# A change to a kernel

A Trainium2 kernel in Tile. Each change is traced through the code before it is run; then its result is given, and at the end why.

## The inputs

From the reference program:

~~~python
kernel_name = 'mk_gps_d2_gnn_r16_e8e491'
~~~

The reference program's inputs, by name, type and shape:

~~~text
x: float32 [625, 512]
src: int32 [10000]
dst: int32 [10000]
edge_type_2: int32 [10000]
L0_gnn_basis1: float32 [30, 512, 512]
L0_gnn_att1: float32 [2, 30]
L0_gnn_gate_w1: float32 [2, 512, 1]
L0_gnn_root1: float32 [512, 512]
L0_gnn_bias1: float32 [512]
L0_gnn_basis2: float32 [30, 512, 512]
L0_gnn_att2: float32 [2, 30]
L0_gnn_gate_w2: float32 [2, 512, 1]
L0_gnn_root2: float32 [512, 512]
L0_gnn_bias2: float32 [512]
L0_mix_kqv_w: float32 [512, 1536]
L0_mix_kqv_b: float32 [1536]
L0_mix_proj_w: float32 [512, 512]
L0_mix_proj_b: float32 [512]
L0_mix_n1_g: float32 [512]
L0_mix_n1_b: float32 [512]
L0_mix_n2_g: float32 [512]
L0_mix_n2_b: float32 [512]
L0_mix_mlp_w1: float32 [512, 512]
L0_mix_mlp_b1: float32 [512]
L0_mix_mlp_w2: float32 [512, 512]
L0_mix_mlp_b2: float32 [512]
L0_mix_w: float32 [256, 512]
L0_ffn_router_w: float32 [64, 512]
L0_ffn_w1: float32 [128, 512]
L0_ffn_b1: float32 [128]
L0_ffn_w2: float32 [512, 128]
L0_ffn_b2: float32 [512]
L1_gnn_norm1_g: float32 [512]
L1_gnn_norm1_b: float32 [512]
L1_gnn_norm2_g: float32 [512]
L1_gnn_norm2_b: float32 [512]
L1_gnn_W_conv: float32 [512, 512]
L1_gnn_b_conv: float32 [512]
L1_gnn_Wq: float32 [512, 512]
L1_gnn_Wk: float32 [512, 512]
L1_gnn_Wv: float32 [512, 512]
L1_gnn_Wo: float32 [512, 512]
L1_gnn_proj: float32 [256, 64]
L1_mix_w_qkv: float32 [1536, 512]
L1_mix_w_proj: float32 [512, 512]
L1_mix_b_proj: float32 [512]
L1_ffn_Wg: float32 [512, 8]
L1_ffn_bg: float32 [8]
L1_ffn_W1: float32 [8, 512, 2048]
L1_ffn_b1: float32 [8, 2048]
L1_ffn_W2: float32 [8, 2048, 512]
L1_ffn_b2: float32 [8, 512]
~~~

## The kernel

This version passes the check below. Parts that the changes do not touch are left out, as marked.

~~~python
from contextlib import ExitStack
import numpy as np
import concourse.bass as bass
import concourse.tile as tile
from concourse import mybir
from concourse.bass import ds
from concourse._compat import with_exitstack
F32 = mybir.dt.float32
F32R = mybir.dt.float32r
F16 = mybir.dt.float16
BF16 = mybir.dt.bfloat16
I32 = mybir.dt.int32
U32 = mybir.dt.uint32
AF = mybir.ActivationFunctionType
OP = mybir.AluOpType
AX = mybir.AxisListType
PSUM = bass.MemoryType.PSUM
N, D = 625, 512
TP, NT = 125, 5
FC, FW = 4, 628
HALF = 314
E = 10000
EP, ET = 125, 80
NB, NR = 30, 2
CAPT = 9
NKEY = 2 * NT
NS = NKEY * CAPT
OD1, OD2 = 320, 352
BLK = 8
@with_exitstack
def gps_kernel(ctx: ExitStack, tc: tile.TileContext, I: dict, out: bass.AP, dbg=None):
    nc = tc.nc
    V, S, G, T, Q = nc.vector, nc.scalar, nc.gpsimd, nc.tensor, nc.sync
    def dump(name, ap):
        if dbg is not None:
            dbg(tc, name, ap)
    cp = ctx.enter_context(tc.tile_pool(name="cp", bufs=1))
    big = ctx.enter_context(tc.tile_pool(name="big", bufs=1))
    sm = ctx.enter_context(tc.tile_pool(name="sm", bufs=2))
    dram = ctx.enter_context(tc.tile_pool(name="dram", bufs=1, space=bass.MemoryType.DRAM))
    top = ExitStack()
    bp_ = []
    NF, NW, NBAS = 8, 8, 6
    def ftile(name, dt=F32):
        return big.tile([128, 2576], dt, tag="F", name=name, bufs=NF)
    def fm(t):
        return t[:, : FC * FW].rearrange("p (c n) -> p c n", c=FC)
    def tm(t):
        return t[:TP, : NT * D].rearrange("p (t d) -> p t d", t=NT)
    def wtile(name, dt=F32):
        return big.tile([128, 2048], dt, tag="W", name=name, bufs=NW)
    def w4(t):
        return t.rearrange("p (c o) -> p c o", c=FC)
    def f32(ap):
        return ap.bitcast(F32)
    jp = cp.tile([128, 128], I32, name="jp")
    G.iota(jp, pattern=[[1, 128]], base=0, channel_multiplier=-1)
    ident = cp.tile([128, 128], F32, name="ident")
    V.tensor_scalar(ident, jp, 0.0, None, op0=OP.is_equal)
    tri = cp.tile([128, 128], BF16, name="tri")
    V.tensor_scalar(tri, jp, 0.0, None, op0=OP.is_gt)
    onesb = cp.tile([128, 128], BF16, name="onesb")
    V.memset(onesb, 1.0)
    ones_r = cp.tile([128, 128], F32R, name="ones_r")
    V.memset(f32(ones_r), 1.0)
    eps5, eps3 = 1e-5, 1e-3
    def colbias(name, n=FC):
        t = cp.tile([128, n], F32, name="c_" + name)
        Q.dma_start(t, I[name])
        return t
    def rowbias(name, tag="rb", src=None, bufs=1):
        a = I[name] if src is None else src
        t = sm.tile([128, D], F32, name="r_" + name, tag=tag, bufs=bufs)
        Q.dma_start(t[:TP], bass.AP(tensor=a.tensor, offset=a.offset, ap=[[0, TP], [1, D]]))
        return t[:TP]
    def split_w(raw, name, lo_eng=None):
        hi = wtile(name + "_hi", F32R)
        lo = wtile(name + "_lo", F32R)
        S.copy(hi, raw)
        (lo_eng or G).tensor_tensor(lo, raw, f32(hi), op=OP.subtract)
        return w4(hi), w4(lo)
    def load_w(src, name, scale=None, lo_eng=None):
        raw = wtile(name + "_raw")
        Q.dma_start(w4(raw), src.rearrange("(c p) o -> p c o", p=128))
        if scale is None:
            return split_w(raw, name, lo_eng)
        hi = wtile(name + "_hi", F32R)
        lo = wtile(name + "_lo", F32R)
        for c in range(FC):
            S.activation(w4(hi)[:, c], w4(raw)[:, c], AF.Copy, scale=scale[:, c : c + 1])
            V.scalar_tensor_tensor(w4(lo)[:, c], w4(raw)[:, c], scale[:, c : c + 1],
                                   f32(w4(hi)[:, c]), op0=OP.mult, op1=OP.subtract)
        return w4(hi), w4(lo)
    def rsqrt(var, eps, p, n):
        r = sm.tile([p, 4, n], F32, name="rsq", tag="rsq")
        ve, vh, y, t = (r[:, k] for k in range(4))
        V.tensor_scalar_add(ve, var, eps)
        V.tensor_single_scalar(t.bitcast(I32), ve.bitcast(I32), 1, op=OP.arith_shift_right)
        V.tensor_scalar(y.bitcast(I32), t.bitcast(I32), -1.0, float(0x5F3759DF), op0=OP.mult, op1=OP.add)
        V.tensor_scalar_mul(vh, ve, -0.5)
        for _ in range(3):
            V.tensor_tensor(t, y, y, op=OP.mult)
            V.tensor_tensor(t, t, vh, op=OP.mult)
            V.scalar_tensor_tensor(y, t, 1.5, y, op0=OP.add, op1=OP.mult)
        return y
    def layernorm(src, eps, dst):
        mv = sm.tile([TP, NT, 2], F32, name="ln_mv", tag="ln_mv")
        for t in range(NT):
            st = sm.tile([TP, 6], F32, name="ln_st", tag="ln_st")
            V.bn_stats(st, src[:, t])
            V.bn_aggr(mv[:, t], st)
        rs = rsqrt(mv[:, :, 1], eps, TP, NT)
        for t in range(NT):
            V.tensor_scalar(dst[:, t], src[:, t], mv[:, t, 0:1], rs[:, t : t + 1],
                            op0=OP.subtract, op1=OP.mult)
    def pad(t):
        V.memset(f32(t)[:, :, N:FW], 0.0)
    L = ExitStack()
    bp_.append(top.enter_context(tc.tile_pool(name="bas", bufs=1)))
    pp = L.enter_context(tc.tile_pool(name="pp", bufs=1, space=PSUM))
    def ps2(name):
        return pp.tile([128, 2, 512], F32, tag="mm", name=name, bufs=2)
    def ps1(name):
        return pp.tile([128, 512], F32, tag="b", name=name, bufs=3)
    def to_fm(src, name, full=None, split=True):
        if split:
            hi, lo = fm(ftile(name + "_hi", F32R)), fm(ftile(name + "_lo", F32R))
            pad(hi)
            pad(lo)
        if full is not None:
            pad(full)
        for t in range(NT):
# ... lines 133 to 136 left out
            if split:
                S.copy(hi[:, :, sl], ps[:, :, :TP])
                V.tensor_tensor(lo[:, :, sl], ps[:, :, :TP], f32(hi[:, :, sl]), op=OP.subtract)
            if full is not None:
                V.tensor_copy(full[:, :, sl], ps[:, :, :TP])
        return (hi, lo) if split else None
    def mm_fm(ps, pairs, m, first=True, last=True):
        n = len(pairs)
        for i, ((wh, wl), (xh, xl)) in enumerate(pairs):
            for c in range(FC):
                wm = slice(128 * m, 128 * m + 128)
                seq = [(wh, xh), (wh, xl), (wl, xh)]
                for j, (w, x) in enumerate(seq):
                    for h in range(2):
                        T.matmul(ps[:, h, :HALF], w[:, c, wm], x[:, c, HALF * h : HALF * h + HALF],
                                 start=first and i == 0 and c == 0 and j == 0,
                                 stop=last and i == n - 1 and c == FC - 1 and j == 2)
    def mm_tm(ps, pairs, t, ncols=512):
        n = len(pairs)
        for i, ((xh, xl), (wh, wl)) in enumerate(pairs):
            for c in range(FC):
                sl = slice(TP * t, TP * t + TP)
                seq = [(xh, wh), (xh, wl), (xl, wh)]
                for j, (x, w) in enumerate(seq):
                    T.matmul(ps, x[:, c, sl], w[:, c, :ncols], start=i == 0 and c == 0 and j == 0,
                             stop=i == n - 1 and c == FC - 1 and j == 2)
    def v2(ps):
        return ps[:, :, :HALF]
    def h2(ap):
        return ap.rearrange("p (h n) -> p h n", h=2)
# ... lines 167 to 170 left out
    for nm in ("src", "dst", "edge_type_2"):
        ti = sm.tile([EP, ET], I32, name="ei_" + nm, tag="ei", bufs=1)
        Q.dma_start(ti, I[nm].rearrange("(p t) -> p t", p=EP))
        tf = cp.tile([EP, ET], F32, name="ef_" + nm)
        V.tensor_copy(tf, ti)
        edges[nm] = tf
    bias1 = colbias("L0_gnn_bias1")
    n1g, n1b = colbias("L0_mix_n1_g"), colbias("L0_mix_n1_b")
# ... lines 179 to 187 left out
    for ly in (1, 2):
        a = I[f"L0_gnn_att{ly}"]
        t = cp.tile([128, NR, NB], F32, name=f"att{ly}")
        Q.dma_start(t, bass.AP(tensor=a.tensor, offset=a.offset, ap=[[0, 128], [NB, NR], [1, NB]]))
        b = cp.tile([120, 144], F32, name=f"attbd{ly}")
        V.memset(b, 0.0)
        for r in range(NR):
            for ic in range(4):
                k = 16 + r * 64 + ic * 16
                Q.dma_start(b[ic * NB : ic * NB + NB, k : k + 1], a[r].rearrange("(b o) -> b o", o=1))
        att[ly] = (t, b)
    xn_t = ftile("xn")
    xn = tm(xn_t)
    layernorm(tm(x_sb), eps5, xn)
    dump("xn", xn)
    AT = [cp.tile([128, NT, FW], F32R, name=f"AT{r}") for r in range(NR)]
    def build_adjacency():
        base = ftile("adj")
        off = [ET * NKEY]
        def carve(p, shape, dt, at=None):
            n = -(-int(np.prod(shape)) * (4 if dt in (F32, I32) else 2) // 4)
            o = off[0] if at is None else at
            if at is None:
                off[0] += n
            t = base[:p, o : o + n]
            t = t if dt == F32 else t.bitcast(dt)
            if len(shape) == 2:
                t = t.rearrange("p (a b) -> p a b", b=shape[1])
            return t
        srcf, dstf, tyf = edges["src"], edges["dst"], edges["edge_type_2"]
        for r in range(NR):
            V.memset(f32(AT[r])[:, :, N:FW], 0.0)
        io10 = carve(128, [NKEY], F32)
        G.iota(io10, pattern=[[1, NKEY]], base=0, channel_multiplier=0,
               allow_small_or_imprecise_dtypes=True)
        ioS = carve(128, [NS], F16)
        G.iota(ioS, pattern=[[1, NS]], base=0, channel_multiplier=0,
               allow_small_or_imprecise_dtypes=True)
        io128 = carve(128, [128], F16)
        G.iota(io128, pattern=[[1, 128]], base=0, channel_multiplier=0,
               allow_small_or_imprecise_dtypes=True)
        it = carve(EP, [ET], F32)
        V.tensor_scalar(it, srcf, float(TP), None, op0=OP.is_ge)
        for k in range(2, NT):
            V.scalar_tensor_tensor(it, srcf, float(TP * k), it, op0=OP.is_ge, op1=OP.add)
        il1 = carve(EP, [ET], F32)
        V.scalar_tensor_tensor(il1, it, -float(TP), srcf, op0=OP.mult, op1=OP.add)
        V.tensor_scalar_add(il1, il1, 1.0)
        j1 = carve(EP, [ET], F32)
        V.tensor_scalar_add(j1, dstf, 1.0)
        key = carve(EP, [ET], F32)
        V.scalar_tensor_tensor(key, tyf, float(NT), it, op0=OP.mult, op1=OP.add)
        oh = carve(EP, [ET, NKEY], BF16)
        V.tensor_tensor(oh, key.rearrange("p (t o) -> p t o", o=1).broadcast_to([EP, ET, NKEY]),
                        io10[:EP].rearrange("p (o k) -> p o k", o=1).broadcast_to([EP, ET, NKEY]),
                        op=OP.is_equal)
        pt = ps1("ab_tot")
        for k in range(NKEY):
            T.matmul(pt[:ET, k : k + 1], oh[:, :, k], onesb[:EP, 0:1], start=True, stop=True)
        totb = carve(ET, [NKEY], BF16)
        V.tensor_copy(totb, pt[:ET, :NKEY])
        pv = carve(ET, [ET, NKEY], BF16)
        V.tensor_tensor(pv, tri[:ET, :ET].rearrange("p (t o) -> p t o", o=1).broadcast_to([ET, ET, NKEY]),
                        totb.rearrange("p (o k) -> p o k", o=1).broadcast_to([ET, ET, NKEY]),
                        op=OP.mult)
        rk = ps2("ab_rank")
        hw = ET * NKEY // 2
        ohf = oh.rearrange("p t k -> p (t k)")
        pvf = pv.rearrange("p t k -> p (t k)")
        for h in range(2):
            T.matmul(rk[:EP, h, :hw], tri[:EP, :EP], ohf[:, hw * h : hw * h + hw], start=True, stop=False)
            T.matmul(rk[:EP, h, :hw], onesb[:ET, :EP], pvf[:, hw * h : hw * h + hw], start=False, stop=True)
        prod = carve(EP, [ET, NKEY], F32, at=0)
        pf = prod.rearrange("p t k -> p (t k)")
        V.tensor_tensor(pf.rearrange("p (h n) -> p h n", h=2), rk[:EP, :, :hw],
                        ohf.rearrange("p (h n) -> p h n", h=2), op=OP.mult)
        pos = carve(EP, [ET], F32)
        V.tensor_reduce(pos, prod, axis=AX.X, op=OP.add)
        pc = ps1("ab_cnt")
        T.matmul(pc[:, :NKEY], onesb[:ET, :], totb, start=True, stop=True)
        cm = carve(128, [1], F32)
        V.tensor_reduce(cm, pc[:, :NKEY], axis=AX.X, op=OP.max)
        flag = cp.tile([128, 1], I32, name="flag")
        V.tensor_copy(flag, cm)
        posi = carve(EP, [ET], I32)
        V.tensor_copy(posi, pos)
        V.tensor_single_scalar(posi, posi, 7, op=OP.arith_shift_right)
        hi = carve(EP, [ET], F32)
        V.tensor_copy(hi, posi)
        slo = carve(EP, [ET], F32)
        V.scalar_tensor_tensor(slo, hi, -128.0, pos, op0=OP.mult, op1=OP.add)
        shi = carve(EP, [ET], F32)
        V.scalar_tensor_tensor(shi, key, float(CAPT), hi, op0=OP.mult, op1=OP.add)
        ioN = carve(128, [N + 1], F16, at=2 * NS)[:, :N]
        G.iota(ioN, pattern=[[1, N]], base=1, channel_multiplier=0,
               allow_small_or_imprecise_dtypes=True)
        pp_ = ps1("ab_perm")
        for t in range(ET):
            sh = sm.tile([EP, 128 + 2 * NS], F16, name="sh", tag="U", bufs=2)
            so = sh[:, :128]
            V.tensor_scalar(so, io128[:EP], slo[:, t : t + 1], None, op0=OP.is_equal)
            hh = sh[:, 128:].rearrange("p (a s) -> p a s", a=2)
            V.tensor_scalar(hh[:, 0], ioS[:EP], shi[:, t : t + 1], il1[:, t : t + 1],
                            op0=OP.is_equal, op1=OP.mult)
            V.tensor_scalar(hh[:, 1], ioS[:EP], shi[:, t : t + 1], j1[:, t : t + 1],
                            op0=OP.is_equal, op1=OP.mult)
            T.matmul(pp_[:, : 2 * NS], so, sh[:, 128:],
                     start=t == 0, stop=t == ET - 1)
        srt = carve(128, [2, NS], F32, at=0)
        S.copy(srt.rearrange("p a s -> p (a s)"), pp_[:, : 2 * NS])
        for k in range(NKEY):
            r, i = divmod(k, NT)
            pa = ps2("ab_a")
            for s in range(CAPT):
                col = k * CAPT + s
                oo = sm.tile([128, N + TP], F16, name="oo", tag="T", bufs=3)
                oi = oo[:, N:]
                V.tensor_scalar(oi, ioN[:, :TP], srt[:, 0, col : col + 1], None, op0=OP.is_equal)
                oj = oo[:, :N]
                V.tensor_scalar(oj, ioN, srt[:, 1, col : col + 1], None, op0=OP.is_equal)
                for jt in range(NT):
                    b, q = divmod(jt, 4)
                    T.matmul(pa[:TP, b, TP * q : TP * q + TP], oj[:, TP * jt : TP * jt + TP], oi,
                             start=s == 0 and q == 0, stop=s == CAPT - 1, skip_group_check=True)
            dst = AT[r][:TP, :, TP * i : TP * i + TP]
            S.copy(dst[:, :4], pa[:TP, 0, : 4 * TP].rearrange("p (q n) -> p q n", q=4))
            S.copy(dst[:, 4], pa[:TP, 1, :TP])
        return flag
    flag = build_adjacency()
    ATf = [dram.tile([NT, TP, FW], F32, name=f"ATf{r}") for r in range(NR)]
    ASf = dram.tile([NT, TP, FW], F32, name="ASf")
    ALLE = (mybir.EngineType.PE, mybir.EngineType.Activation, mybir.EngineType.DVE, mybir.EngineType.Pool, mybir.EngineType.SP)
    def crowded():
        return nc.values_load(flag[0:1, 0:1], min_val=0, max_val=E) > CAPT * 128
    def dense_adjacency():
        iof = sm.tile([128, N], F32, name="iof", tag="T", bufs=3)
        G.iota(iof, pattern=[[1, N]], base=0, channel_multiplier=0, allow_small_or_imprecise_dtypes=True)
        zero = sm.tile([128, N + TP], F16, name="zero", tag="T", bufs=3)
        V.memset(zero, 0.0)
        ecol = {k: I[k].rearrange("(p t) -> p t", p=EP) for k in ("src", "dst", "edge_type_2")}
        def count(part, row, col, r, dst):
            ps = ps2("dn")
            for h in range(2):
                T.matmul(ps[:TP, h, :HALF], zero[:EP, :TP], zero[:EP, :HALF], start=True, stop=False, skip_group_check=True)
            with tc.For_i(0, ET) as t:
                ei = sm.tile([EP, 3], I32, name="dn_i", tag="rb", bufs=1)
                for k, nm in enumerate((row, col, "edge_type_2")):
                    Q.dma_start(ei[:, k : k + 1], ecol[nm][:, ds(t, 1)])
                ef = sm.tile([EP, 4], F32, name="dn_f", tag="gate")
                V.tensor_copy(ef[:, :3], ei)
                V.tensor_scalar_add(ef[:, 0:1], ef[:, 0:1], -float(TP * part))
                V.tensor_single_scalar(ef[:, 3:4], ef[:, 2:3], float(r) if r is not None else 0.0,
                                       op=OP.is_equal if r is not None else OP.is_ge)
                oh = sm.tile([EP, FW + TP], F16, name="dn_o", tag="U", bufs=2)
                V.memset(oh, 0.0)
                V.tensor_scalar(oh[:, FW:], iof[:EP, :TP], ef[:, 0:1], None, op0=OP.is_equal)
                V.tensor_scalar(oh[:, :N], iof[:EP], ef[:, 1:2], ef[:, 3:4], op0=OP.is_equal, op1=OP.mult)
                for h in range(2):
                    T.matmul(ps[:TP, h, :HALF], oh[:, FW:], oh[:, HALF * h : HALF * h + HALF],
                             start=False, stop=False, skip_group_check=True)
            o = sm.tile([TP, FW], F32, name="dn_out", tag="T", bufs=3)
            V.tensor_copy(h2(o), ps[:TP, :, :HALF])
            Q.dma_start(dst, o)
        for part in range(NT):
            for r in range(NR):
                count(part, "dst", "src", r, ATf[r][part])
            count(part, "src", "dst", None, ASf[part])
    dump("AT0", f32(AT[0][:TP]))
    dump("AT1", f32(AT[1][:TP]))
    def mix0():
# ... lines 358 to 362 left out
        for c in range(FC):
# ... lines 364 to 367 left out
            full = sm.tile([128, N], F32, name="hfull", tag="T", bufs=3)
# ... lines 369 to 373 left out
        wT = {}
        wraw = wtile("mixw_raw")
        ww = w4(wraw)[:, :, :256]
        Q.dma_start(ww, I["L0_mix_w"].rearrange("(c p) o -> p c o", p=128))
        wt = wtile("mixw", F32R).rearrange("p (a c o) -> p a c o", a=2, c=FC)
        S.copy(wt[:, 0], ww)
        G.tensor_tensor(wt[:, 1], ww, f32(wt[:, 0]), op=OP.subtract)
        wT = (wt[:, 0], wt[:, 1])
        half_c = cp.tile([128, 2], F32, name="half_c")
        V.memset(half_c, -0.5)
        def feature_side(which, off):
            W = load_w(I["L0_mix_kqv_w"][:, 512 * off : 512 * off + 512], "kqv%d" % off)
            xh, xl = fm(ftile(which + "T_hi", F32R)), fm(ftile(which + "T_lo", F32R))
            pxd = ps1(which + "_xd")
            for m in range(FC):
# ... lines 389 to 393 left out
                sq = sm.tile([128, FW], F32, name="sq", tag="T", bufs=3)
# ... lines 395 to 398 left out
            nxd = sm.tile([TP, 2 * NT], F32, name="nxd", tag="nxd")
# ... lines 400 to 406 left out
        for t, ps, nx in feature_side("k", 0):
            e = sm.tile([TP, 256], F32, name="kpe", tag="U", bufs=2)
# ... lines 409 to 413 left out
        for t, ps, nx in feature_side("q", 1):
            e = sm.tile([TP, 256], F32, name="kpe", tag="U", bufs=2)
# ... lines 416 to 422 left out
        VW = 514
# ... lines 424 to 427 left out
        W = load_w(I["L0_mix_kqv_w"][:, 1024:1536], "kqv2")
        vb = rowbias("L0_mix_kqv_b_v")
        for t in range(NT):
            ps = ps1("v")
            mm_tm(ps[:TP], [(hT, W)], t)
            vf = sm.tile([TP, D], F32, name="vf", tag="U", bufs=2)
# ... lines 434 to 452 left out
        for t in range(NT):
# ... lines 454 to 460 left out
            den = sm.tile([TP, 1], F32, name="den", tag="den")
# ... lines 462 to 466 left out
        W = load_w(I["L0_mix_proj_w"], "proj")
# ... lines 468 to 480 left out
        for c in range(FC):
# ... lines 482 to 485 left out
            full = sm.tile([128, N], F32, name="hfull", tag="T", bufs=3)
# ... lines 487 to 491 left out
        W = load_w(I["L0_mix_mlp_w1"], "mlp1")
        gT = (fm(ftile("gT_hi", F32R)), fm(ftile("gT_lo", F32R)))
        for m in range(FC):
            ps = ps2("mlp1")
            mm_fm(ps, [(W, yT)], m)
            full = sm.tile([128, FW], F32, name="gfull", tag="T", bufs=3)
# ... lines 498 to 500 left out
        W = load_w(I["L0_mix_mlp_w2"], "mlp2")
        b2 = rowbias("L0_mix_mlp_b2")
        for t in range(NT):
            ps = ps1("mlp2")
            mm_tm(ps[:TP], [(gT, W)], t)
            G.tensor_tensor(y2[:, t], y2[:, t], b2, op=OP.add)
            xr = sm.tile([TP, D], F32, name="xr", tag="U", bufs=2)
            Q.dma_start(xr, I["x"][TP * t : TP * t + TP])
            G.tensor_tensor(y2[:, t], y2[:, t], xr, op=OP.add)
            V.tensor_tensor(y2[:, t], y2[:, t], ps[:TP], op=OP.add)
        return y2
    xmix = mix0()
    dump("xmix", xmix)
    def relation_weights(ly, od):
        n = D - od
        at, abd = att[ly]
        raws = [w4(wtile(f"w{ly}_{r}")) for r in range(NR)]
        bd, bp = I[f"basisd{ly}"], I[f"basisp{ly}"]
        for b in range(NB):
            for hf in range(2):
                bt = bp_[0].tile([128, 2, od], F32, tag="B", name="bas", bufs=NBAS)
                Q.dma_start(bt, bd[b, hf])
                for r in range(NR):
                    o = raws[r][:, 2 * hf : 2 * hf + 2, :od]
                    if b == 0:
                        V.tensor_scalar(o, bt, at[:, r, b : b + 1], None, op0=OP.mult)
                    else:
                        V.scalar_tensor_tensor(o, bt, at[:, r, b : b + 1], o, op0=OP.mult, op1=OP.add)
        for blk in range(BLK if n else 0):
            ps = pp.tile([128, 512], F32, tag="cb", name="comb", bufs=1)
            for hf in range(4):
                bt = bp_[0].tile([120, 4, n], F32, tag="B", name="basp", bufs=NBAS)
                Q.dma_start(bt, bp[blk, hf])
                for g in range(4):
                    gg = hf * 4 + g
                    T.matmul(ps[:, :n], abd[:, 16 - gg : 144 - gg], bt[:, g], start=gg == 0, stop=gg == 15)
            for r in range(NR):
                p0 = 64 * (blk % 2)
                S.copy(raws[r][p0 : p0 + 64, blk // 2, od:], ps[64 * r : 64 * r + 64, :n])
        return raws
    def gates(gw, XT, name):
        ps = ps2(name)
        mm_fm(ps, [(gw, XT)], 0)
        gs = sm.tile([2, FW], F32, name=name + "_s", tag="T", bufs=3)
        S.activation(h2(gs), ps[:2, :, :HALF], AF.Sigmoid)
        pt = ps1(name + "_t")
        for t in range(NT):
            T.transpose(pt[:TP, 2 * t : 2 * t + 2], gs[:, TP * t : TP * t + TP], ident[:2, :2])
        g = sm.tile([TP, NT, NR], F32, name=name, tag="gate")
        V.tensor_copy(g.rearrange("p t r -> p (t r)"), pt[:TP, : NT * NR])
        return g
    gate_w = {}
    for ly in (1, 2):
        raw = sm.tile([128, FC, NR], F32, name="gwraw", tag="gwraw")
        Q.dma_start(raw, I[f"gate{ly}"])
        t = cp.tile([128, 2, FC, 2], F32R, name=f"gw{ly}")
        S.copy(t[:, 0], raw)
        V.tensor_tensor(t[:, 1], raw, f32(t[:, 0]), op=OP.subtract)
        gate_w[ly] = t
    def gate_stationary(ly):
        wt = wtile("gate", F32R)
        V.memset(f32(wt[:, :1024]), 0.0)
        v = wt[:, :1024].rearrange("p (a c o) -> p a c o", a=2, c=FC)
        for a in range(2):
            V.tensor_copy(v[:, a, :, :NR], f32(gate_w[ly][:, a]))
        return v[:, 0], v[:, 1]
    def aggregate_dense(src_d, g, r, z):
        for m in range(FC):
            ps = ps2("zd")
            for t in range(NT):
                y = sm.tile([TP, 128], F32, name="yd", tag="U", bufs=2)
                Q.dma_start(y, src_d[:, t, 128 * m : 128 * m + 128])
                V.tensor_scalar(y, y, g[:, t, r : r + 1], None, op0=OP.mult)
                a = sm.tile([TP, FW], F32, name="ad", tag="T", bufs=3)
                Q.dma_start(a, ATf[r][t])
                for h in range(2):
                    T.matmul(ps[:, h, :HALF], y, a[:, HALF * h : HALF * h + HALF], start=t == 0, stop=t == NT - 1)
            S.copy(h2(z[0][:, m]), v2(ps))
            V.tensor_tensor(h2(z[1][:, m]), v2(ps), h2(f32(z[0][:, m])), op=OP.subtract)
    def aggregate(ysrc, g, r, ly):
        yh, yl = ftile("yg_hi", F32R), ftile("yg_lo", F32R)
        yh, yl = tm(yh), tm(yl)
# ... lines 583 to 596 left out
            V.tensor_tensor(h2(zl[:, m]), v2(ps), h2(f32(zh[:, m])), op=OP.subtract)
        return zh, zl
    xm_d = dram.tile([TP, NT, D], F32, name="xm_d")
    Q.dma_start(xm_d, xmix)
    raws = relation_weights(1, OD1)
    xT = to_fm(xn, "xnT")
    g = gates(gate_stationary(1), xT, "gate1")
    xn_d = dram.tile([TP, NT, D], F32, name="xn_d")
    Q.dma_start(xn_d, xn)
    Z = [aggregate(xn, g, r, 1) for r in range(NR)]
    with tc.If(crowded()):
        dense_adjacency()
        for r in range(NR):
            aggregate_dense(xn_d, g, r, Z[r])
    Wr = [split_w(raws[r].rearrange("p c o -> p (c o)"), f"w1_{r}") for r in range(NR)]
    Wroot = load_w(I["L0_gnn_root1"], "root1")
    h1T = fm(ftile("h1T"))
    for m in range(FC):
        ps = ps2("h1")
        mm_fm(ps, [(Wroot, xT), (Wr[0], Z[0]), (Wr[1], Z[1])], m)
        S.activation(h2(h1T[:, m]), v2(ps), AF.Relu, bias=bias1[:, m : m + 1])
    raws = relation_weights(2, OD2)
    hT = (fm(ftile("h1T_hi", F32R)), fm(ftile("h1T_lo", F32R)))
    for m in range(FC):
        S.copy(hT[0][:, m], h1T[:, m])
        V.tensor_tensor(hT[1][:, m], h1T[:, m], f32(hT[0][:, m]), op=OP.subtract)
    h1 = tm(ftile("h1"))
    for t in range(NT):
        ps = ps1("h1t")
        for c in range(FC):
            T.transpose(ps[:TP, 128 * c : 128 * c + 128], h1T[:, c, TP * t : TP * t + TP], ident)
        S.copy(h1[:, t], ps[:TP])
    dump("h1", h1)
    g = gates(gate_stationary(2), hT, "gate2")
    h1_d = dram.tile([TP, NT, D], F32, name="h1_d")
    Q.dma_start(h1_d, h1)
    Z = [aggregate(h1, g, r, 2) for r in range(NR)]
    with tc.If(crowded()):
        for r in range(NR):
            aggregate_dense(h1_d, g, r, Z[r])
    Wr = [split_w(raws[r].rearrange("p c o -> p (c o)"), f"w2_{r}") for r in range(NR)]
    Wroot = load_w(I["L0_gnn_root2"], "root2")
    x1 = tm(ftile("x1"))
    Q.dma_start(x1, xm_d)
    bias2 = rowbias("L0_gnn_bias2")
    for t in range(NT):
        ps = ps1("x1")
        mm_tm(ps[:TP], [(hT, Wroot), (Z[0], Wr[0]), (Z[1], Wr[1])], t)
        G.tensor_tensor(x1[:, t], x1[:, t], bias2, op=OP.add)
        V.tensor_tensor(x1[:, t], x1[:, t], ps[:TP], op=OP.add)
    dump("x1", x1)
    def ffn0(x1):
        lx = ftile("ln2")
        layernorm(x1, eps5, tm(lx))
        xT = to_fm(tm(lx), "x1T")
        raw = wtile("f0raw")
        rw = raw[:, :1024].rearrange("p (a c o) -> p a c o", a=2, c=FC)
        for k in range(2):
            Q.dma_start(rw[:, 0, :, 64 * k : 64 * k + 64], I["L0_ffn_router_w"].rearrange("(c p) o -> p c o", p=128))
        Q.dma_start(rw[:, 1], I["L0_ffn_w1"].rearrange("(c p) o -> p c o", p=128))
        Q.dma_start(raw[:, 1024:1536], I["L0_ffn_w2"])
        hi, lo = wtile("f0hi", F32R), wtile("f0lo", F32R)
        S.copy(hi[:, :1536], raw[:, :1536])
        G.tensor_tensor(lo[:, :1536], raw[:, :1536], f32(hi[:, :1536]), op=OP.subtract)
# ... lines 661 to 663 left out
        lg = sm.tile([64, FW], F32, name="lg", tag="T", bufs=3)
# ... lines 665 to 667 left out
        full = sm.tile([128, FW], F32, name="f0full", tag="T", bufs=3)
        S.activation(h2(full), v2(ps), AF.Gelu, bias=fb1)
# ... lines 670 to 675 left out
        rb = ftile("route")
        r3 = [rb[:TP, 320 * k : 320 * k + 320].rearrange("p (t e) -> p t e", t=NT) for k in range(6)]
        pr, oh, mk, pm, io64, _ = r3
        ptv = pt[:TP, :320].rearrange("p (t e) -> p t e", t=NT)
        mx = sm.tile([TP, NT], F32, name="mx", tag="mx")
        V.tensor_reduce(mx, ptv, axis=AX.X, op=OP.max)
        V.tensor_tensor(pr, ptv, mx.rearrange("p (t o) -> p t o", o=1).broadcast_to([TP, NT, 64]), op=OP.subtract)
        S.activation(pr, pr, AF.Exp)
        V.tensor_reduce(mx, pr, axis=AX.X, op=OP.add)
        V.reciprocal(mx, mx)
        V.tensor_tensor(pr, pr, mx.rearrange("p (t o) -> p t o", o=1).broadcast_to([TP, NT, 64]), op=OP.mult)
        ix = sm.tile([TP, NT, 8], U32, name="ix", tag="ix")
        for t in range(NT):
            m8 = sm.tile([TP, 8], F32, name="m8", tag="m8")
            V.max(m8, pr[:, t])
            V.max_index(ix[:, t], m8, pr[:, t])
        ixf = sm.tile([TP, NT, 2], F32, name="ixf", tag="ixf")
        V.tensor_copy(ixf, ix[:, :, :2])
        G.iota(io64, pattern=[[0, NT], [1, 64]], base=0, channel_multiplier=0, allow_small_or_imprecise_dtypes=True)
        V.tensor_tensor(oh, io64, ixf[:, :, 0:1].broadcast_to([TP, NT, 64]), op=OP.is_equal)
        V.tensor_tensor(mk, io64, ixf[:, :, 1:2].broadcast_to([TP, NT, 64]), op=OP.is_equal)
        V.tensor_tensor(mk, mk, oh, op=OP.add)
        mb = sm.tile([TP, NT, 64], BF16, name="mb", tag="T", bufs=3)
        V.tensor_copy(mb, mk)
        V.tensor_tensor(pm, pr, mk, op=OP.mult)
# ... lines 701 to 708 left out
        gk = sm.tile([TP, NT], F32, name="gk", tag="gk")
        V.tensor_reduce(gk, pm, axis=AX.X, op=OP.add)
# ... lines 711 to 723 left out
    ex = ctx.enter_context(tc.tile_pool(name="ex", bufs=1))
    def xtile(name, dt=F32):
        return ex.tile([128, 2576], dt, tag="X", name=name, bufs=1)
    def bn_cols(src, g, name):
        mv = ex.tile([128, FC, 2], F32, name=name + "_mv", tag="bn_mv", bufs=2)
        for c in range(FC):
            st = ex.tile([128, 2, 6], F32, name="bn_st", tag="bn_st", bufs=2)
            V.bn_stats(st[:, 0], src[:, c, :512])
            V.bn_stats(st[:, 1], src[:, c, 512:N])
            V.bn_aggr(mv[:, c], st)
        y = rsqrt(mv[:, :, 1], eps5, 128, FC)
        sc = ex.tile([128, FC], F32, name=name + "_sc", tag="bn_sc", bufs=2)
        V.tensor_tensor(sc, y, g, op=OP.mult)
        return mv, sc
    def layer1(x2):
# ... lines 739 to 743 left out
        AS = AT[1]
# ... lines 745 to 751 left out
        ones_r = sm.tile([128, 128], F32R, name="ones_r", tag="U", bufs=2)
        V.memset(f32(ones_r), 1.0)
        ps = ps2("deg")
        for t in range(NT):
            for h in range(2):
                T.matmul(ps[:, h, :HALF], ones_r[:TP], AS[:TP, t, HALF * h : HALF * h + HALF],
                         start=t == 0, stop=t == NT - 1)
        rdeg = wtile("rdeg")[:, :FW]
        V.tensor_scalar_max(h2(rdeg), v2(ps), 1.0)
        V.reciprocal(rdeg, rdeg)
# ... lines 762 to 767 left out
        for t in range(NT):
# ... lines 769 to 772 left out
            V.tensor_tensor(xbl[:, t], ps[:TP], f32(xbh[:, t]), op=OP.subtract)
        Wc = load_w(I["L1_gnn_W_conv"], "wconv")
        ah, al = fm(ftile("agg_hi", F32R)), fm(ftile("agg_lo", F32R))
        for m in range(FC):
# ... lines 777 to 783 left out
            fl = sm.tile([128, FW], F32, name="agf", tag="T", bufs=3)
# ... lines 785 to 787 left out
        with tc.If(crowded()):
            onesf = sm.tile([128, 128], F32, name="onesf", tag="U", bufs=2)
            V.memset(onesf, 1.0)
            for m in range(-1, FC):
                ps = ps2("aggd")
                for t in range(NT):
                    a = sm.tile([TP, FW], F32, name="asd", tag="T", bufs=3)
# ... lines 795 to 803 left out
                else:
                    fl = sm.tile([128, FW], F32, name="agf", tag="T", bufs=3)
# ... lines 806 to 813 left out
        def raw_w(name):
            w = wtile(name)
            Q.dma_start(w4(w), I[name].rearrange("(c p) o -> p c o", p=128))
            return w4(w)
        sc4 = 64.0 ** -0.25
        pj = sm.tile([128, 256], F32, name="projT", tag="U", bufs=2)
        for k in range(2):
            Q.dma_start(pj[64 * k : 64 * k + 64], I["L1_gnn_proj"])
        hb = ex.tile([128, 2], F32, name="hb", tag="hb", bufs=1)
        V.memset(hb, 0.0)
        V.memset(hb[0:64, 0:1], 0.5)
        V.memset(hb[64:128, 1:2], 0.5)
        sa = wtile("att_small").rearrange("p (k c n) -> p k c n", k=4, c=FC)
        expu = {}
        for k, nm in enumerate(("Wq", "Wk")):
            W = raw_w("L1_gnn_" + nm)
            ps = ps1(nm).rearrange("p (c n) -> p c n", c=FC)
            for m in range(FC):
                for c in range(FC):
                    T.matmul(ps[:, m], W[:, c, 128 * m : 128 * m + 128], full[:, c, :128], start=c == 0, stop=c == FC - 1)
            tq, sq = sa[:, 2 * k], sa[:, 2 * k + 1]
            S.activation(tq, ps, AF.Copy, scale=sc4)
            S.activation(sq, tq, AF.Square)
            pd = ps1("diag")
            for c in range(FC):
                T.matmul(pd[:, 2 * c : 2 * c + 2], sq[:, c], hb, start=True, stop=True)
            dg = ex.tile([128, 8], F32, name="dg", tag="dg", bufs=2)
            V.tensor_copy(dg, pd[:, :8])
            eu = wtile("expu" + nm).rearrange("p (h m) -> p h m", h=8)
            expu[nm] = eu
            for hg in range(2):
                pu = ps2("u")
                puv = pu.rearrange("p b (h m) -> p (b h) m", m=256)
                for hh in range(4):
                    h = 4 * hg + hh
                    po = 64 * (h % 2)
                    T.matmul(puv[:, 2 * (hh % 2) + hh // 2], tq[po : po + 64, h // 2], pj[po : po + 64], start=True, stop=True)
                mx = ex.tile([128, 4], F32, name="umax", tag="umax", bufs=2)
                V.tensor_reduce(mx, puv, axis=AX.X, op=OP.max)
                if nm == "Wk":
                    pt = ps1("kmaxT")
                    T.transpose(pt[:4, :128], mx, ident)
                    m1 = ex.tile([4, 1], F32, name="kmax1", tag="kmax1", bufs=2)
                    V.tensor_reduce(m1, pt[:4, :128], axis=AX.X, op=OP.max)
                    dgm = ex.tile([4, 4 + 128], F32, name="kmaxd", tag="kmaxd", bufs=2)
                    V.tensor_scalar(dgm[:, :4], ident[:4, :4], m1, None, op0=OP.mult)
                    V.memset(dgm[:, 4:], 1.0)
                    pb = ps1("kmaxB")
                    T.matmul(pb[:, :4], dgm[:, 4:], dgm[:, :4], start=True, stop=True)
                    V.tensor_copy(mx, pb[:, :4])
                nb = ex.tile([128, 4], F32, name="unb", tag="unb", bufs=2)
                V.scalar_tensor_tensor(nb.rearrange("p (b k) -> p b k", b=2), mx.rearrange("p (b k) -> p b k", b=2), -1.0,
                                       dg[:, 4 * hg : 4 * hg + 4].rearrange("p (k b) -> p b k", b=2),
                                       op0=OP.mult, op1=OP.subtract)
                for hh in range(4):
                    q = 2 * (hh % 2) + hh // 2
                    S.activation(eu[:, 4 * hg + hh], puv[:, q], AF.Exp, bias=nb[:, q : q + 1])
                ev = eu[:, 4 * hg : 4 * hg + 4]
                V.tensor_scalar(ev, ev, 1.0 / 16, 1e-6, op0=OP.mult, op1=OP.add)
        W = raw_w("L1_gnn_Wv")
# ... lines 874 to 876 left out
        av = sm.tile([128, 8, 65], F32, name="av", tag="T", bufs=3)
        V.memset(av[:, :, 64:65], 1.0)
        S.copy(av[:, :, :64], ps.rearrange("p (h d) -> p h d", h=8))
        kv = wtile("att_kv")[:, : 2 * 8 * 65].rearrange("p (m h d) -> p m h d", m=2, h=8)
        for mc in range(2):
            ps = ps2("akv")
            for h in range(8):
                T.matmul(ps[:, h // 4, 65 * (h % 4) : 65 * (h % 4) + 65],
                         expu["Wk"][:, h, 128 * mc : 128 * mc + 128], av[:, h], start=True, stop=True)
            for b in range(2):
                S.copy(kv[:, mc, 4 * b : 4 * b + 4], ps[:, b, :260].rearrange("p (h d) -> p h d", h=4))
        qT = wtile("att_qT").rearrange("p (k n) -> p k n", n=128)
        for b in range(4):
            pt = ps1("qfT").rearrange("p (k n) -> p k n", n=128)
            for k in range(4):
                h, mc = divmod(4 * b + k, 2)
                T.transpose(pt[:, k], expu["Wq"][:, h, 128 * mc : 128 * mc + 128], ident)
            (V.tensor_copy if b % 2 else S.copy)(qT[:, 4 * b : 4 * b + 4], pt)
        ps = ps2("attn")
# ... lines 896 to 899 left out
        at = sm.tile([128, 8, 64], F32, name="attn", tag="T", bufs=3)
        for b in range(2):
            pv = ps[:, b, :260].rearrange("p (h d) -> p h d", h=4)
            z = ex.tile([128, 4, 1], F32, name="z", tag="az", bufs=2)
            V.tensor_scalar_add(z, pv[:, :, 64:65], 1e-6)
            V.reciprocal(z, z)
            V.tensor_tensor(at[:, 4 * b : 4 * b + 4], pv[:, :, :64], z.broadcast_to([128, 4, 64]), op=OP.mult)
        pt = ps1("attnT").rearrange("p (c n) -> p c n", c=FC)
        atf = at.rearrange("p h d -> p (h d)")
        for c in range(FC):
            T.transpose(pt[:, c], atf[:, 128 * c : 128 * c + 128], ident)
        atT = sm.tile([128, FC, 128], F32, name="attnT", tag="T", bufs=3)
        S.copy(atT, pt)
        W = raw_w("L1_gnn_Wo")
# ... lines 914 to 917 left out
        ao = sm.tile([128, FC, 128], F32, name="ao", tag="U", bufs=2)
# ... lines 919 to 927 left out
        def phi(dst, ps, view, p):
            e = sm.tile([128, FW], F32, name="phi", tag="T", bufs=3)[:p]
            e = h2(e) if view else e[:, :D]
            S.activation(e, ps, AF.Exp)
            V.tensor_scalar_min(e, e, 1.0)
            V.scalar_tensor_tensor(dst, ps, 0.0, e, op0=OP.max, op1=OP.add)
        wqkv = I["L1_mix_w_qkv"]
        W = load_w(wqkv[:, 512:1024], "mk")
# ... lines 936 to 940 left out
        W = load_w(wqkv[:, 1024:], "mv")
# ... lines 942 to 946 left out
        W = load_w(wqkv[:, :512], "mq")
# ... lines 948 to 957 left out
        bd = sm.tile([128, FC, 128], F32, name="bd", tag="U", bufs=2)
# ... lines 959 to 969 left out
        W = load_w(I["L1_mix_w_proj"], "mproj")
        bb = ex.tile([128, FC], F32, name="bb", tag="bb", bufs=2)
        V.tensor_tensor(bb, bproj, b2n, op=OP.add)
# ... lines 973 to 990 left out
    raw = ex.tile([128, FC, 8], F32, name="wg", tag="wg", bufs=1)
    Q.dma_start(raw, I["Wg"])
    bgc = ex.tile([8, 1], F32, name="bg", tag="bg", bufs=1)
    Q.dma_start(bgc, I["bg"])
    wt = wtile("wgp", F32R)
    V.memset(f32(wt[:, :1024]), 0.0)
    wv = wt[:, :1024].rearrange("p (a c o) -> p a c o", a=2, c=FC)
# ... lines 998 to 1001 left out
    lg = sm.tile([8, FW], F32, name="lg1", tag="T", bufs=3)
# ... lines 1003 to 1006 left out
    rt = sm.tile([TP, 8, NT, 8], F32, name="rt", tag="U", bufs=2)
    lgt, m8, oh1, oh2, cmb, io8 = (rt[:, k] for k in range(6))
    V.tensor_copy(lgt, pt[:TP, :40].rearrange("p (t e) -> p t e", t=NT))
    ix = sm.tile([TP, NT, 8], U32, name="ix", tag="ix")
# ... lines 1011 to 1013 left out
    ixf = sm.tile([TP, NT, 2], F32, name="ixf", tag="ixf")
    V.tensor_copy(ixf, ix[:, :, :2])
    G.iota(io8, pattern=[[0, NT], [1, 8]], base=0, channel_multiplier=0, allow_small_or_imprecise_dtypes=True)
    V.tensor_tensor(oh1, io8, ixf[:, :, 0:1].broadcast_to([TP, NT, 8]), op=OP.is_equal)
    V.tensor_tensor(oh2, io8, ixf[:, :, 1:2].broadcast_to([TP, NT, 8]), op=OP.is_equal)
    w12 = ex.tile([TP, 2, NT, 1], F32, name="w12", tag="w12", bufs=2)
    V.tensor_tensor(w12[:, 1], m8[:, :, 1:2], m8[:, :, 0:1], op=OP.subtract)
# ... lines 1021 to 1025 left out
    mb = ex.tile([TP, NT, 8], BF16, name="mb1", tag="mb1", bufs=1)
    V.tensor_tensor(mb, oh1, oh2, op=OP.add)
    V.tensor_tensor(oh2, oh2, w12[:, 1].broadcast_to([TP, NT, 8]), op=OP.mult)
    V.tensor_tensor(cmb, cmb, oh2, op=OP.add)
# ... lines 1030 to 1032 left out
    ky = ex.tile([128, 3, 8], F32, name="ky", tag="ky", bufs=1)
# ... lines 1034 to 1036 left out
    ei = ex.tile([TP, 8], U32, name="ei", tag="eidx", bufs=1)
    V.max_index(ei, ky[:TP, 1], ky[:TP, 0])
    ef = ex.tile([TP, 8], F32, name="ef", tag="ef", bufs=1)
    V.tensor_copy(ef, ei)
    eidx = ex.tile([TP, 8], I32, name="eidx", tag="eii", bufs=1)
    V.tensor_copy(eidx, ef)
    cs = ex.tile([TP, 8, NT], F32, name="cs", tag="cs", bufs=1)
    for p in range(8):
        V.tensor_scalar(oh1, io8, ef[:, p : p + 1], None, op0=OP.is_equal)
        V.tensor_tensor(oh1, oh1, cmb, op=OP.mult)
        V.tensor_reduce(cs[:, p], oh1, axis=AX.X, op=OP.add)
    na = ex.tile([TP, 2], I32, name="na", tag="na", bufs=1)
    nf = ex.tile([TP, 8], F32, name="nf", tag="nf", bufs=1)
    V.tensor_scalar(nf, ky[:TP, 1], 1.0, None, op0=OP.is_ge)
    V.tensor_reduce(ky[:TP, 2, 0:1], nf, axis=AX.X, op=OP.add)
    V.tensor_copy(na[:, 0:1], ky[:TP, 2, 0:1])
# ... lines 1053 to 1056 left out
    with tc.tile_pool(name="fy", bufs=1, space=PSUM) as fy:
        def expert(e, wts, b1, b2):
            ys = [fy.tile([128, 512], F32, tag="y", name=f"y{t}", bufs=5) for t in range(NT)]
            def hidden(f2):
                raw = wtile("fraw").rearrange("p (k w o) -> p k w o", k=2, w=2)
                for k in range(2):
                    Q.dma_start(raw[:, k, 0], I["W1"][ds(e, 1), 2 * f2 + k].rearrange("e p c j -> (e p) (c j)"))
                    Q.dma_start(raw[:, k, 1], I["W2"][ds(e, 1), 2 * f2 + k].rearrange("e p o -> (e p) o"))
                hi, lo = wtile("fhi", F32R), wtile("flo", F32R)
                S.copy(hi, raw.rearrange("p k w o -> p (k w o)"))
                G.tensor_tensor(lo, raw.rearrange("p k w o -> p (k w o)"), f32(hi), op=OP.subtract)
                return [w.rearrange("p (k w o) -> p k w o", k=2, w=2) for w in (hi, lo)]
            for f2 in range(8):
                hv, lv = hidden(f2)
                for k in range(2):
# ... lines 1072 to 1074 left out
                    ht = big.tile([128, 2576], F32R, tag="F", name="hT", bufs=NF)[:, : 2 * FW]
                    ht = ht.rearrange("p (a n) -> p a n", a=2)
                    for h in range(2):
                        hs = slice(HALF * h, HALF * h + HALF)
                        ps = fy.tile([128, 512], F32, tag="h", name="hps", bufs=3)
# ... lines 1080 to 1083 left out
                        fl = sm.tile([128, FW], F32, name="hfull", tag="T", bufs=3)[:, :HALF]
# ... lines 1085 to 1091 left out
            for t in range(NT):
                yb = sm.tile([TP, D], F32, name="yb", tag="U", bufs=2)
                V.tensor_tensor(yb, ys[t][:TP], b2, op=OP.add)
                V.scalar_tensor_tensor(x3[:, t], yb, wts[:, t : t + 1], x3[:, t], op0=OP.mult, op1=OP.add)
        def expert_bias(e):
            b1 = ex.tile([128, 16], F32, name="eb1", tag="eb1", bufs=2)
            Q.dma_start(b1, I["b1"][ds(e, 1)].rearrange("e p f -> (e p) f"))
            b2 = sm.tile([TP, D], F32, name="eb2", tag="rb", bufs=1)
            Q.dma_start(b2, I["L1_ffn_b2"][ds(e, 1)].broadcast_to([TP, D]))
            return b1, b2
# ... lines 1102 to 1105 left out
        cs_d = dram.tile([8, TP, NT], F32, name="cs_d")
        Q.dma_start(cs_d.rearrange("k p t -> p k t"), cs)
        ei_d = dram.tile([1, 8], I32, name="ei_d")
        Q.dma_start(ei_d, eidx[0:1])
        nact = nc.values_load(na[0:1, 0:1], min_val=0, max_val=8)
        with tc.For_i(2, nact) as p:
            cw = ex.tile([TP, NT], F32, name="cw", tag="cw", bufs=1)
            Q.dma_start(cw, cs_d[ds(p, 1)].rearrange("k p t -> (k p) t"))
            el = ex.tile([1, 1], I32, name="el", tag="el", bufs=1)
# ... lines 1115 to 1120 left out
def layout(inputs):
    a = {k: np.ascontiguousarray(v) for k, v in inputs.items()}
    o = {}
    def col(v):
        return np.ascontiguousarray(v.reshape(-1, 128).T)
    for k in ("x", "src", "dst", "edge_type_2", "L0_gnn_att1", "L0_gnn_att2", "L0_gnn_root1", "L0_gnn_root2",
              "L0_gnn_bias2", "L0_mix_kqv_w", "L0_mix_proj_w", "L0_mix_proj_b", "L0_mix_mlp_w1",
              "L0_mix_mlp_w2", "L0_mix_mlp_b2", "L0_ffn_b2", "L1_gnn_W_conv", "L1_gnn_Wq", "L1_gnn_Wk",
              "L1_gnn_Wv", "L1_gnn_Wo", "L1_ffn_b2"):
        o[k] = a[k]
    for k in ("L0_gnn_bias1", "L0_mix_n1_g", "L0_mix_n1_b", "L0_mix_n2_g", "L0_mix_n2_b", "L0_mix_mlp_b1",
              "L0_ffn_b1", "L1_gnn_norm1_g", "L1_gnn_norm1_b", "L1_gnn_norm2_g", "L1_gnn_norm2_b",
              "L1_gnn_b_conv", "L1_mix_b_proj"):
        o[k] = col(a[k])
    o["L0_mix_kqv_b_c"] = col(a["L0_mix_kqv_b"][:1024])
    o["L0_mix_kqv_b_v"] = a["L0_mix_kqv_b"][1024:].copy()
    for k in ("L0_mix_w", "L0_ffn_router_w", "L0_ffn_w1", "L0_ffn_w2", "L1_gnn_proj", "L1_mix_w_qkv", "L1_mix_w_proj"):
        o[k] = np.ascontiguousarray(a[k].T)
    for ly, od in ((1, OD1), (2, OD2)):
        b = a[f"L0_gnn_basis{ly}"]
        o[f"basisd{ly}"] = np.ascontiguousarray(
            b[:, :, :od].reshape(NB, 2, 2, 128, od).transpose(0, 1, 3, 2, 4))
        n = D - od
        o[f"basisp{ly}"] = np.ascontiguousarray(
            b[:, :, od:].reshape(NB, BLK, 4, 4, 4, n).transpose(1, 3, 2, 0, 4, 5).reshape(BLK, 4, 120, 4, n))
        g = a[f"L0_gnn_gate_w{ly}"].reshape(2, 4, 128)
        o[f"gate{ly}"] = np.ascontiguousarray(g.transpose(2, 1, 0))
    o["Wg"] = np.ascontiguousarray(a["L1_ffn_Wg"].reshape(4, 128, 8).transpose(1, 0, 2))
    o["bg"] = a["L1_ffn_bg"].reshape(8, 1).copy()
# ... lines 1150 to 1153 left out
def kernel(**inputs):
    import concourse.bacc as bacc
    from concourse.bass_utils import run_bass_kernel_spmd
    nc = bacc.Bacc("TRN2", target_bir_lowering=False, num_devices=1)
    arrays = {f"in_{k}": v for k, v in layout(inputs).items()}
    I = {k[3:]: nc.dram_tensor(k, v.shape, mybir.dt.from_np(v.dtype), kind="ExternalInput").ap()
         for k, v in arrays.items()}
    out = nc.dram_tensor("out_0", (N, D), F32, kind="ExternalOutput").ap()
    with tile.TileContext(nc) as tc:
        gps_kernel(tc, I, out)
    r = run_bass_kernel_spmd(nc, [arrays], core_ids=[0])
    return r.results[0]["out_0"]
~~~

## The check

Each version is built for the chip and then run in the instruction-level simulator with its race detector on. The run must end, and the outputs must be finite and agree with the reference within bounds. A version can fail by a data race, a semaphore race, a deadlock, NaN or inf, wrong values, a read of memory that it has not written, or a refusal by the build. The simulator fills memory that was never written with NaN and refuses most reads of bytes that still belong to an earlier tile. Tile gives a tile its slot at its first write; tiles of one tag take their slots in the order in which the code first writes them, while other ready work may be reordered; a deadlock over slots is found when the kernel is built.

## Change 1, to the kernel above

~~~diff
--- before.py
+++ after.py
@@ -40,7 +40,7 @@
     dram = ctx.enter_context(tc.tile_pool(name="dram", bufs=1, space=bass.MemoryType.DRAM))
     top = ExitStack()
     bp_ = []
-    NF, NW, NBAS = 8, 8, 6
+    NF, NW, NBAS = 8, 6, 5
     def ftile(name, dt=F32):
         return big.tile([128, 2576], dt, tag="F", name=name, bufs=NF)
     def fm(t):
@@ -220,7 +220,7 @@
         io10 = carve(128, [NKEY], F32)
         G.iota(io10, pattern=[[1, NKEY]], base=0, channel_multiplier=0,
                allow_small_or_imprecise_dtypes=True)
-        ioS = carve(128, [NS], F16)
+        ioS = carve(128, [NS], F32)
         G.iota(ioS, pattern=[[1, NS]], base=0, channel_multiplier=0,
                allow_small_or_imprecise_dtypes=True)
         io128 = carve(128, [128], F16)
@@ -281,20 +281,20 @@
         ioN = carve(128, [N + 1], F16, at=2 * NS)[:, :N]
         G.iota(ioN, pattern=[[1, N]], base=1, channel_multiplier=0,
                allow_small_or_imprecise_dtypes=True)
+        pk = carve(EP, [2 * ET], F16)
+        pkv = pk.rearrange("p (t a) -> p t a", a=2)
+        V.tensor_copy(pkv[:, :, 0], il1)
+        V.tensor_copy(pkv[:, :, 1], j1)
+        pk = pk.bitcast(F32)
         pp_ = ps1("ab_perm")
         for t in range(ET):
             sh = sm.tile([EP, 128 + 2 * NS], F16, name="sh", tag="U", bufs=2)
-            so = sh[:, :128]
-            V.tensor_scalar(so, io128[:EP], slo[:, t : t + 1], None, op0=OP.is_equal)
-            hh = sh[:, 128:].rearrange("p (a s) -> p a s", a=2)
-            V.tensor_scalar(hh[:, 0], ioS[:EP], shi[:, t : t + 1], il1[:, t : t + 1],
+            V.tensor_scalar(sh[:, :128], io128[:EP], slo[:, t : t + 1], None, op0=OP.is_equal)
+            V.tensor_scalar(sh[:, 128:].bitcast(F32), ioS[:EP], shi[:, t : t + 1], pk[:, t : t + 1],
                             op0=OP.is_equal, op1=OP.mult)
-            V.tensor_scalar(hh[:, 1], ioS[:EP], shi[:, t : t + 1], j1[:, t : t + 1],
-                            op0=OP.is_equal, op1=OP.mult)
-            T.matmul(pp_[:, : 2 * NS], so, sh[:, 128:],
-                     start=t == 0, stop=t == ET - 1)
-        srt = carve(128, [2, NS], F32, at=0)
-        S.copy(srt.rearrange("p a s -> p (a s)"), pp_[:, : 2 * NS])
+            T.matmul(pp_[:, : 2 * NS], sh[:, :128], sh[:, 128:], start=t == 0, stop=t == ET - 1)
+        srt = carve(128, [NS, 2], F32, at=0)
+        S.copy(srt.rearrange("p s a -> p (s a)"), pp_[:, : 2 * NS])
         for k in range(NKEY):
             r, i = divmod(k, NT)
             pa = ps2("ab_a")
@@ -302,9 +302,9 @@
                 col = k * CAPT + s
                 oo = sm.tile([128, N + TP], F16, name="oo", tag="T", bufs=3)
                 oi = oo[:, N:]
-                V.tensor_scalar(oi, ioN[:, :TP], srt[:, 0, col : col + 1], None, op0=OP.is_equal)
+                V.tensor_scalar(oi, ioN[:, :TP], srt[:, col, 0:1], None, op0=OP.is_equal)
                 oj = oo[:, :N]
-                V.tensor_scalar(oj, ioN, srt[:, 1, col : col + 1], None, op0=OP.is_equal)
+                V.tensor_scalar(oj, ioN, srt[:, col, 1:2], None, op0=OP.is_equal)
                 for jt in range(NT):
                     b, q = divmod(jt, 4)
                     T.matmul(pa[:TP, b, TP * q : TP * q + TP], oj[:, TP * jt : TP * jt + TP], oi,
@@ -514,7 +514,7 @@
     def relation_weights(ly, od):
         n = D - od
         at, abd = att[ly]
-        raws = [w4(wtile(f"w{ly}_{r}")) for r in range(NR)]
+        raws = [w4(bp_[0].tile([128, 2048], F32, tag="R", name=f"w{ly}_{r}", bufs=2)) for r in range(NR)]
         bd, bp = I[f"basisd{ly}"], I[f"basisp{ly}"]
         for b in range(NB):
             for hf in range(2):
@@ -825,6 +825,8 @@
         V.memset(hb[64:128, 1:2], 0.5)
         sa = wtile("att_small").rearrange("p (k c n) -> p k c n", k=4, c=FC)
         expu = {}
+        def ytile(name):
+            return ex.tile([128, 2048], F32, tag="Y", name=name, bufs=2)
         for k, nm in enumerate(("Wq", "Wk")):
             W = raw_w("L1_gnn_" + nm)
             ps = ps1(nm).rearrange("p (c n) -> p c n", c=FC)
@@ -839,7 +841,7 @@
                 T.matmul(pd[:, 2 * c : 2 * c + 2], sq[:, c], hb, start=True, stop=True)
             dg = ex.tile([128, 8], F32, name="dg", tag="dg", bufs=2)
             V.tensor_copy(dg, pd[:, :8])
-            eu = wtile("expu" + nm).rearrange("p (h m) -> p h m", h=8)
+            eu = ytile("expu" + nm).rearrange("p (h m) -> p h m", h=8)
             expu[nm] = eu
             for hg in range(2):
                 pu = ps2("u")
~~~

### Trace

1. The diff, hunk by hunk.
   - `NF, NW, NBAS = 8, 6, 5`: tag "W" in pool `big` goes from 8 to 6 slots of 8192 bytes. Tag "B" in pool `bas` goes from 6 to 5.
   - `ioS` becomes F32, 90 words instead of 45, which shifts every later carve in `adj`.
   - A new carve `pk` holds il1 and j1 as F16 pairs. One `tensor_scalar` through an F32 view replaces two. `srt` changes to `[NS, 2]`.
   - `oi` and `oj` read `srt[:, col, 0:1]` and `srt[:, col, 1:2]`.
   - `relation_weights` takes `raws` from tag "R" (2 slots) in `bas` instead of tag "W".
   - `ytile`, tag "Y" (2 slots) in `ex`, now holds the two `expu` tiles instead of "W".

2. Does `adj` still hold its carves? It is 2576 words wide, with `off` starting at 800. The running ends are: io10 810, ioS 900, io128 964, it 1044, il1 1124, j1 1204, key 1284, oh 1684, totb 1689, pv 2089, pos 2169, cm 2170, posi 2250, hi 2330, slo 2410, shi 2490, pk 2570. That is 6 words inside the tile. The fixed carves are prod [0,800), ioN [180,493) and srt [0,180). srt and ioN do not overlap, and prod was last read by the reduce into pos.

3. Is the packed multiply exact? il1 is 1..125 and j1 is 1..625, all exact in F16. Both halves of `pk` are written by the two `V.tensor_copy` lines before any read. Seen as F32, the high half is F16(j1), between 0x3C00 (j1 = 1) and about 0x60E2 (j1 = 625). The F32 exponent fields run from 120 to 193, so the value is a normal number. Times 1.0 it keeps its bits, and times 0.0 it is +0.0, which is two F16 zeros. The Trainium skill's VectorE page states that the engine computes in FP32 and that two `[P, 1]` scalars must share a dtype. `shi` and `pk` are both F32, so that rule holds.

4. Do layout and alignment follow? `sh` has 308 F16 elements. `sh[:, 128:]` is 180 F16, or 90 F32, starting at byte 256 of the row, which is a multiple of 4. ioS has 90 elements. Column 2s holds il1 and 2s+1 holds j1. The matmul writes `pp_[:, :180]` in that order, and `srt` as `p (s a)` with a = 2 matches. For t=0 `start` is true, for t=40 neither flag is set, for t=79 `stop` is true. At k=0, s=0 `col` is 0; at k=9, s=8 it is 89, the last row of srt. The consumers read a=0 for i and a=1 for j, so the adjacency hunks close.

5. Space, as changes. During `bas`: W loses 2 × 8192 = 16384, R adds 16384, and B loses one slot of 3072 bytes (4 × 192 × 4). The net is −3072. During `ex`: W loses 16384 and Y adds 16384, net zero if `bas` is closed by then. The line closing `top` is not printed. The printed large tags suggest that it precedes `ex`: F 82432, W 65536, AT 25120, T, U and rb come close to the limit with the old `bas` of 18432, leaving no room for another X of 10304. No space fault is established.

6. Tags B and R. Each `bt` is read by two VectorE operations, or by four matmuls, and then dies, so 5 slots suffice. `raws` of layer 1 takes both R slots. The splits into `Wr` are the last printed readers, and they precede `relation_weights(2, OD2)`. Layer 2 therefore gets both slots provided the layer 1 splits can run.

7. Tag W with 6 slots, in code order. In `mix0`, `mixw` stays live while `load_w` takes raw, hi and lo, which makes four as far as printed lines show. Lines in `feature_side` and elsewhere are left out and are not relied on. `gate_stationary(1)` takes one tile, which is read by the gate matmuls and is then free.

8. Layer 1 after the aggregation:
   `Wr = [split_w(raws[r]..., f"w1_{r}") for r in range(NR)]`
   `Wroot = load_w(I["L0_gnn_root1"], "root1")`
   For r=0, w1_0_hi and w1_0_lo take slots 1 and 2. For r=1, w1_1_hi and w1_1_lo take 3 and 4. In `load_w`, root1_raw takes 5 at its DMA, and root1_hi takes 6 at `S.copy(hi, raw)`. Then `tensor_tensor(lo, raw, f32(hi), op=OP.subtract)` first writes root1_lo, which needs a seventh slot.

9. Can any of the six be free by then? root1_raw and root1_hi are operands of the very instruction that first writes root1_lo, so neither is released before it. The four Wr tiles are read in
   `mm_fm(ps, [(Wroot, xT), (Wr[0], Z[0]), (Wr[1], Z[1])], m)`
   for m = 0..3. Within m=0 the sequence `(wh, xh), (wh, xl), (wl, xh)` for i=0 reads root1_lo at c=0, j=2, before any matmul of i=1 or i=2 in the same accumulation tile. The last reads of Wr come at m=3, later still. So the Wr slots wait for the matmuls, the matmuls wait for root1_lo, and root1_lo waits for a slot.

10. Could another order avoid the cycle? Tiles of one tag are first written in code order, so root1_lo cannot go ahead of the Wr tiles. Even in another order, the Wroot and Wr pairs must all be resident across the m loop: six tiles, plus the raw while lo is formed, makes seven. Is this count consistent with the passing code? There the two `raws` also sat in W. With 8 slots, raws and Wr gave 2 + 4 = 6. Once the splits ran, the raws freed theirs, and 4 + 3 = 7 fitted. Moving `raws` away removes two tiles from the earlier moment but none from this one.

11. Layer 2 repeats it: four Wr tiles, then root2 raw, hi and lo, all needed by `mm_tm(ps[:TP], [(hT, Wroot), (Z[0], Wr[0]), (Z[1], Wr[1])], t)`.

12. The Y tag: expuWq and expuWk take one slot each and stay live to the `qT` transposes. Two tiles in two slots do not block each other.

13. Weighing. The packed F16 pairs, the carve offsets, the R and Y tags and the space changes close. The W tag needs seven live tiles at root1_lo and has six, on every schedule. The forecast is a cyclic wait over slots, found when the kernel is built.

Verdict before the run: it deadlocks (chance of passing: 3 in 100).

### Result

The version deadlocked.

~~~text
DeadlockException: Deadlock detected!
Tile root1_lo_4154 (needed by I-4156, InstTensorTensor from kernel.py::80) is waiting for a slot of tag 'W' of pool 'big' (bufs=6); all of that tag's slots are held by root1_hi_4153, root1_raw_4151, w1_0_hi_4143, w1_0_lo_4144, w1_1_hi_4147, w1_1_lo_4148.
Tile r_L0_ffn_b2_5937 (needed by I-5938, InstDMACopy from kernel.py::74) is waiting for a slot of tag 'rb' of pool 'sm' (bufs=1); all of that tag's slots are held by r_L0_gnn_bias2_5541.
Tile h1_4306 (needed by I-4307, InstMatmult from kernel.py::151) is waiting for a slot of tag 'mm' of pool 'pp' (bufs=2); all of that tag's slots are held by h1_4158, h1_4232.
If the tiles on a line above must be live at the same time, raise bufs= for their tag or give some of them another tag.
  line 1164, in kernel: with tile.TileContext(nc) as tc:
~~~

## Trying a fix

Steps 8 to 10 found this fault: root1_lo_4154 is their seventh tile, and the message's six holders, root1_hi_4153, root1_raw_4151 and four w1 tiles, fill `W` (bufs=6). Step 11's root2 repeats it. Tag `R`, idle after the splits, can hold both root raws.

~~~diff
--- before.py
+++ after.py
@@ -80,6 +80,6 @@
         (lo_eng or G).tensor_tensor(lo, raw, f32(hi), op=OP.subtract)
         return w4(hi), w4(lo)
-    def load_w(src, name, scale=None, lo_eng=None):
-        raw = wtile(name + "_raw")
+    def load_w(src, name, scale=None, lo_eng=None, raw=None):
+        raw = wtile(name + "_raw") if raw is None else raw
         Q.dma_start(w4(raw), src.rearrange("(c p) o -> p c o", p=128))
         if scale is None:
@@ -610,5 +610,6 @@
             aggregate_dense(xn_d, g, r, Z[r])
     Wr = [split_w(raws[r].rearrange("p c o -> p (c o)"), f"w1_{r}") for r in range(NR)]
-    Wroot = load_w(I["L0_gnn_root1"], "root1")
+    Wroot = load_w(I["L0_gnn_root1"], "root1",
+                   raw=bp_[0].tile([128, 2048], F32, tag="R", name="root1_raw", bufs=2))
     h1T = fm(ftile("h1T"))
     for m in range(FC):
@@ -636,5 +637,6 @@
             aggregate_dense(h1_d, g, r, Z[r])
     Wr = [split_w(raws[r].rearrange("p c o -> p (c o)"), f"w2_{r}") for r in range(NR)]
-    Wroot = load_w(I["L0_gnn_root2"], "root2")
+    Wroot = load_w(I["L0_gnn_root2"], "root2",
+                   raw=bp_[0].tile([128, 2048], F32, tag="R", name="root2_raw", bufs=2))
     x1 = tm(ftile("x1"))
     Q.dma_start(x1, xm_d)
~~~

In each layer `W` holds four Wr tiles plus the root's hi and lo, exactly six. The root raw waits only for a `raws` tile already split, and its own split frees `R` for layer 2. No slot count or size changes, so space stays as in change 1. The remaining risks are a later `W` peak of seven in left-out lines of layer 1, and the space in `ex`; both seem less likely than a pass. Chance of passing: 82 in 100.

The patched version passed the check.

The run confirms the cure for the check, with both root loads moved; neither was run alone, and the patched version was not run on a chip. It adds no slot, and change 1 stays whole. It adds waits: each root raw's DMA waits for a split to release an `R` slot, and `relation_weights(2, OD2)` cannot hold both `raws` until root1's split is done. The feared later peak and `ex` space did not fail.

## Why change 1 failed

The deciding rule is that a tag needs a slot for the next tile and one for each tile whose last use cannot come before that tile's first write; an instruction's operands count at its own first write. Outside `If` and loop bodies, a tile whose last use can come earlier only delays that write. That first writes of one tag follow code order comes from the stated check; the counts come from the code. Before the change, `NW` of 8 protected these lines: once both `raws` were split, their slots returned to tag "W" and the seven fitted.

On a chip. The build stops while the instructions are being ordered, so no program exists and nothing reaches a chip.

The trace in hindsight. The forecast of a deadlock was right, and steps 8 and 9 decided it.

Step 10 is false in "Even in another order" and "plus the raw while lo is formed, makes seven". If Wroot were loaded before the Wr splits, raw, hi and lo would be three tiles, the subtract would end raw's life, and hi, lo and four Wr tiles would make six. That is a count from the code; no printed run tried that order.

Step 11's fault in layer 2 is never reached by the failing build. Its "all needed by" is too wide: `mm_tm` reads root2 hi and lo, while raw is read only by the split. Step 12 is too wide as well: in the printed lines expuWk is last read by the "akv" matmuls, and only expuWq lives to the `qT` transposes. In step 1, "every later carve" should except prod, ioN and srt, whose places are fixed by `at=`. None of these slips touches the verdict.

The carve ends in step 2, the exponent fields in step 3 and the byte counts in step 5 recount correctly. Since the patched version passed, the packed pair, the space in `ex` and the Y tag are settled for the simulator.

To carry over. When a tag loses slots, go through its first writes in code order and count, with the new tile, the tiles that cannot be released before that write, its own operands included, and check whether the temporary can use another tag that is idle by then, or be loaded before the long-lived tiles, to lower that peak.
